# Two decoder layers: self and cross attention with top-2 mixture of experts

A Trainium2 kernel in raw Bass, and a series of changes to it. Each change is traced through the code, then its result is given.

The kernel runs two turns of a hardware loop, each taking two groups of four batch items through 32 attention steps: `stage` maps a step to its layer, group, self or cross attention, and batch item. PE computes a query-major score pass for the row maximum, a key-major pass with that maximum folded in through extra contraction rows, and the value products; DVE reduces and normalises, and ACT takes the exponentials and copies out of PSUM. In layer 1 a mask of -1e30 enters the scores, and `CE` weights masked keys separately for rows whose maximum is near -65504. The pieces of the first three expert blocks are spread by `moe_plan` over four slots per step, in the same piece order for every engine. Counting semaphores order everything, including the reuse of the eight PSUM banks.

## The inputs

The reference program's inputs, by name, type and shape:

~~~text
x: float32 [16, 128, 128]
ctx_1024: float32 [16, 128, 128]
mask_BxSxS_ik0: int32 [16, 128, 128]
mask_BxSxS2_if1: int32 [16, 128, 128]
L0_xattn_sa_wq: float32 [128, 128]
L0_xattn_sa_bq: float32 [128]
L0_xattn_sa_wk: float32 [128, 128]
L0_xattn_sa_bk: float32 [128]
L0_xattn_sa_wv: float32 [128, 128]
L0_xattn_sa_bv: float32 [128]
L0_xattn_sa_wo: float32 [128, 128]
L0_xattn_sa_bo: float32 [128]
L0_xattn_ca_wq: float32 [128, 128]
L0_xattn_ca_bq: float32 [128]
L0_xattn_ca_wk: float32 [128, 128]
L0_xattn_ca_bk: float32 [128]
L0_xattn_ca_wv: float32 [128, 128]
L0_xattn_ca_bv: float32 [128]
L0_xattn_ca_wo: float32 [128, 128]
L0_xattn_ca_bo: float32 [128]
L0_xattn_r_w: float32 [128, 8]
L0_xattn_r_b: float32 [8]
L0_xattn_e_w1: float32 [8, 128, 512]
L0_xattn_e_b1: float32 [8, 512]
L0_xattn_e_w2: float32 [8, 512, 128]
L0_xattn_e_b2: float32 [8, 128]
L0_xattn_n1_g: float32 [128]
L0_xattn_n1_b: float32 [128]
L0_xattn_n2_g: float32 [128]
L0_xattn_n2_b: float32 [128]
L0_xattn_n3_g: float32 [128]
L0_xattn_n3_b: float32 [128]
L1_xattn_norm1_w: float32 [128]
L1_xattn_norm2_w: float32 [128]
L1_xattn_norm3_w: float32 [128]
L1_xattn_sa_wq: float32 [128, 128]
L1_xattn_sa_wk: float32 [128, 128]
L1_xattn_sa_wv: float32 [128, 128]
L1_xattn_sa_wo: float32 [128, 128]
L1_xattn_ca_wq: float32 [128, 128]
L1_xattn_ca_wk: float32 [128, 128]
L1_xattn_ca_wv: float32 [128, 128]
L1_xattn_ca_wo: float32 [128, 128]
L1_xattn_gate_w: float32 [8, 128]
L1_xattn_exp_w1: float32 [8, 512, 128]
L1_xattn_exp_w2: float32 [8, 128, 512]
L1_xattn_sh_w1: float32 [512, 128]
L1_xattn_sh_w2: float32 [128, 512]
~~~

## The kernel

This version passes the check below. Parts that the changes do not touch are left out, as marked.

~~~python
from contextlib import ExitStack
import concourse.bass as bass
from concourse import mybir
F32 = mybir.dt.float32
F32R = mybir.dt.float32r
BF16 = mybir.dt.bfloat16
I32 = mybir.dt.int32
ALU = mybir.AluOpType
ACT = mybir.ActivationFunctionType
AX = mybir.AxisListType
B, S, D = 16, 128, 128
H, HD = 16, 8
E0, E1, HID = 8, 9, 512
NE = 8
GB = 4
GROUPS = B // GB
T = GB * S
HC = HID // 128
HALF = H // 2
SR = 32
KR = HALF * HD + SR
LSTEPS = 2 * GB
PHASES = 4
STEPS = PHASES * LSTEPS
TURNS = GROUPS // 2
SLOTS = 4
L0_SLOTS = 10
SCALE = float(HD) ** -0.5
EPS = 1e-5
NEG = -65504.0
BIG = 1e30
ROWS = ["sa_bv", "ca_bv", "sa_bo", "ca_bo", "n1_g", "n1_b", "n2_g", "n2_b", "n3_g", "n3_b"]
COLS = ["n1_g", "n1_b", "n2_g", "n2_b", "norm1_w", "norm2_w", "norm3_w"]
class Signal:
    def __init__(self, sem, per):
        self.sem, self.per = sem, per
    def at(self, turn, k):
        return turn * self.per + k
def moe_first(m):
    return sum((E0, E1)[j // 2] for j in range(m))
def moe_pieces(l):
    n = (E0, E1)[l]
    out = [("h", 0, c) for c in range(HC)]
    for e in range(1, n):
        h, y = [("h", e, c) for c in range(HC)], [("y", e - 1, b) for b in range(GB)]
# ... lines 46 to 50 left out
def moe_slots(m):
    first = SLOTS * (LSTEPS * (m + 1) + 1) + SLOTS - 1
    return first, (L0_SLOTS if m < 2 else SLOTS * (STEPS + 2) - first)
def moe_plan():
    plan = {}
    for m in range(3):
        ps = moe_pieces(m // 2)
        first, count = moe_slots(m)
        for i in range(count):
            lo, hi = (len(ps) * j // count for j in (i, i + 1))
            own = [("lg",)] * (i == 0) + [("le",)] * (i == 1) + ps[lo:hi]
            plan[first + i] = [(m, *x) for x in own]
    return plan
def two_layers(nc, x_tok, x_feat, ctx_feat, m_self, m_selfT, m_cross, m_crossT, att_w, w1_0, w2_0,
# ... lines 65 to 67 left out
    with ctx:
        def sb(name, shape, dt=F32):
            return ctx.enter_context(nc.sbuf_tensor(name, shape, dt))
        def sig(name, per):
            return Signal(ctx.enter_context(nc.semaphore(name)), per)
        WA = sb("WA", [128, 16, 128])
        W1 = [sb("W1a", [128, E0, HID]), sb("W1b", [128, E1, HID])]
        W2 = [sb("W2a", [128, E0, HC, D]), sb("W2b", [128, E1, HC, D])]
        GW = sb("GW", [128, 2, NE])
        RV = sb("RV", [128, len(ROWS) * D + NE])
        CV = sb("CV", [128, len(COLS)])
        CR = sb("CR", [128, 1])
        C64 = sb("C64", [64, 8])
        QB = sb("QB", [64, 4])
        B1 = sb("B1", [128, E0, HC])
        B2 = sb("B2", [NE, D])
        ID = sb("ID", [128, 128])
        IDB = sb("IDB", [128, 128], BF16)
        HM = sb("HM", [64, HALF])
        BEF = sb("BEF", [128, NE, NE])
        BS = sb("BS", [128, 2, D])
        EXPN = sb("EXPN", [128, 3])
        TICK = sb("TICK", [128, 4])
        Xin = sb("Xin", [128, GB, D])
        XFin = sb("XFin", [128, T])
        CF = [sb(f"CF{i}", [128, T]) for i in range(2)]
        X = [sb(f"X{i}", [128, GB, D]) for i in range(2)]
        XA = sb("XA", [128, T])
        XB = sb("XB", [128, T])
        XH = [sb(f"XH{i}", [128, T], F32R) for i in range(2)]
        XL = [sb(f"XL{i}", [128, T], F32R) for i in range(2)]
        XT = sb("XT", [128, 2, D])
        MI = sb("MI", [128, 2, GB, S], I32)
        MA = [sb(f"MA{i}", [128, 4, GB, S], BF16) for i in range(2)]
        MZ = sb("MZ", [128, 2, S])
        MF = sb("MF", [128, 2, GB, 4])
        K9 = sb("K9", [64, 2, 2, S])
        KX = [sb(f"KX{i}", [KR, H, S]) for i in range(3)]
        KB = sb("KB", [KR, H, S], BF16)
        Q9 = [sb(f"Q9{i}", [KR, 2, S]) for i in range(4)]
        QS = [sb(f"QS{i}", [KR, 2, S], BF16) for i in range(4)]
        VA = [sb(f"VA{i}", [128, H, HD + 1]) for i in range(4)]
        MX = sb("MX", [128, 2, H])
        SM = sb("SM", [128, 4, S], BF16)
        NM = sb("NM", [128, 2, 2, SR])
        PT = sb("PT", [128, 2, 4, S])
        CA = sb("CA", [128, 2, H])
        CE = sb("CE", [128, 2, H])
        OT = sb("OT", [128, 2, 4, S])
        CW = sb("CW", [128, 2, H, HD + 1])
        OW = sb("OW", [128, H, HD + 1])
        RS = sb("RS", [128, 2, H])
        AN = sb("AN", [128, 2, D])
        AT = sb("AT", [128, 2, S])
        RR = sb("RR", [128, 2, D])
        BN = sb("BN", [128, 2, 6])
        MV = sb("MV", [128, 2, 2])
        SQ = sb("SQ", [128, D])
        SS = sb("SS", [128, 2])
        RE = sb("RE", [128, 2])
        RD = sb("RD", [128, 2])
        YN = sb("YN", [128, 2, D])
        YG = sb("YG", [128, D])
        JB = sb("JB", [128, GB, 6])
        JM = sb("JM", [128, GB, 2])
        JS = sb("JS", [128, GB])
        JE = sb("JE", [128, GB])
        JD = sb("JD", [128, 2, GB])
        JT = sb("JT", [128, GB, D])
        WH = sb("WH", [128, 2, HID], F32R)
        WL = sb("WL", [128, 2, HID], F32R)
        HT = sb("HT", [128, 2, HC, T])
        LG = sb("LG", [128, GB, NE])
        LM = sb("LM", [128, GB])
        LZ = sb("LZ", [128, GB, NE])
        LE = sb("LE", [128, GB, NE])
        GT = sb("GT", [128, GB, NE, NE])
        EQ = sb("EQ", [128, GB, NE, NE])
        RK = sb("RK", [128, GB, NE])
        GE = sb("GE", [128, GB, NE])
        GS = sb("GS", [128, GB])
        GR = sb("GR", [128, GB])
        G = sb("G", [128, GB, NE])
        GTT = JT[0:NE]
        bank = [ctx.enter_context(nc.psum_tensor(f"bank{i}", [128, 512], F32)) for i in range(8)]
        OB, TB, MB, PB = bank[2:6]
        PK, PV, PQ = PB[0:64, 0:256], PB[:, 256:384], PB[0:64, 0:256]
        S1_TWO, S2_TWO = LSTEPS + 2, LSTEPS + 1
        def s1_bank(n, g):
            return bank[(0, 7)[g % 2]] if n < S1_TWO else bank[0]
        def s2_bank(n, g):
            return bank[(1, 6)[g % 2]] if n < S2_TWO else bank[1]
        def h_bank(m, e, c):
            return bank[(6, 0, 1, 2)[c] if m == 3 else (6, 7)[c % 2] if e == 0 else 6]
        def y_bank(m, e):
            return bank[(7, 3)[e % 2]] if m == 3 else bank[7]
# ... lines 164 to 176 left out
        EX = moe_first(4)
# ... lines 178 to 252 left out
        def row(name):
            i = ROWS.index(name)
            return RV[:, i * D:(i + 1) * D]
        def col(name):
            i = COLS.index(name)
            return CV[:, i:i + 1]
        def stage(n):
            ph, s = divmod(n, LSTEPS)
            return ph // 2, ph % 2, s // GB, s % GB
        def tok(t, b):
            return t[:, b * S:(b + 1) * S]
        def q_input(n):
            l, g, a, b = stage(n)
            return tok([[XFin, XB], [XA, XB]][l][a], b)
        def kv_input(n):
            l, g, a, b = stage(n)
            return tok(CF[g] if a else [XFin, XA][l], b)
        def hidden_done(m, k):
            return (hr, HC * E0 * (m % 2) + k) if m < 2 else (hs, HC * E1 * (m % 2) + k)
        plan = moe_plan()
        def pieces(n, g):
            return plan.get(SLOTS * n + g, ())
        def ends(n):
            return [m for m in range(2) if (sum(moe_slots(m)) - 1) // SLOTS == n]
# ... lines 277 to 280 left out
        def _(sp):
# ... lines 282 to 285 left out
            def x_load(g):
                sp.dma_start(Xin[:], x_tok[:, bass.ds(g * GB, GB), :]).then_inc(x_in.sem, 16)
            def xf_load(g):
                sp.dma_start(XFin[:], x_feat[:, bass.ds(g * T, T)]).then_inc(xf_in.sem, 16)
            def c_load(g, half):
                sp.dma_start(CF[half][:], ctx_feat[:, bass.ds(g * T, T)])\
                    .then_inc(c_in[half].sem, 16)
            def m_load(g, a):
                for i, m in enumerate(((m_self, m_selfT), (m_cross, m_crossT))[a]):
                    sp.dma_start(MI[:, i], m[:, bass.ds(g * GB, GB), :]).then_inc(m_in.sem, 16)
# ... lines 296 to 309 left out
            for l, (a, b) in enumerate(((w1_0, w2_0), (w1_1, w2_1))):
# ... lines 311 to 313 left out
                if l == 0:
                    c_load(1, 1)
            def turn(it, more):
                group = 2 * it
                sp.wait_ge(x0.sem, x0.at(it, 1))
# ... lines 319 to 350 left out
        N_CONST = 11
        @block.tensor
        def _(pe):
# ... lines 354 to 357 left out
            with pe.Fori(0, TURNS) as it:
                def w_of(n):
                    l, g, a, b = stage(n)
                    return (2 * l + a) * 4
                def proj_kv(n):
                    l, g, a, b = stage(n)
                    if l == 0 and a == 0 and b == 0:
                        pe.wait_ge(xf_in.sem, xf_in.at(it, 16 * (g + 1)))
                    if l == 0 and a == 1 and b == 0:
                        pe.wait_ge(c_in[g].sem, c_in[g].at(it, 16))
                    if l == 1 and a == 0 and b == 0:
                        pe.wait_ge(jxc.sem, jxc.at(it, g + 1))
                    if n:
                        pe.wait_ge(qs.sem, qs.at(it, n))
                    w = w_of(n)
                    for h in range(2):
                        pe.matmul(PK[:, h * S:(h + 1) * S], WA[:, w + 1, h * 64:h * 64 + 64],
                                  kv_input(n), start=True, stop=True)
                    pe.matmul(PV, kv_input(n), WA[:, w + 2, :], start=True, stop=True)\
                        .then_inc(pk.sem, 1)
                def proj_q(n):
                    l, g, a, b = stage(n)
                    pe.wait_ge(va.sem, va.at(it, n + 1))
                    if n - 2 >= N0:
                        pe.wait_ge(cw.sem, cw.at(it, n - 2 - N0 + 1))
                    if a == 1:
                        pe.wait_ge(xtc.sem, xtc.at(it, n - GB + 1))
                    w = w_of(n)
                    for h in range(2):
                        mm = pe.matmul(PQ[:, h * S:(h + 1) * S], WA[:, w, h * 64:h * 64 + 64],
                                       q_input(n), start=True, stop=True)
                    mm.then_inc(pq.sem, 1)
                def scores1(n, g):
                    l, gr_, a, b = stage(n)
                    if g == 0:
                        pe.wait_ge(kb.sem, kb.at(it, n + 1))
                        pe.wait_ge(qs.sem, qs.at(it, n + 1))
                        if n == 2 * LSTEPS or n == 3 * LSTEPS:
                            pe.wait_ge(ma.sem, ma.at(it, 2 * gr_ + 2))
                    q = 4 * n + g
                    free = q if n >= S1_TWO else q - 1
                    if free > 0:
                        pe.wait_ge(mx.sem, mx.at(it, free))
                    o = s1_bank(n, g)
                    pe.matmul(o[:], QS[n % 4][:, g // 2, :], KB[:, 4 * g:4 * g + 4, :],
                              start=True, stop=True).then_inc(s1.sem, 1)
                def shift_rows(n):
                    pe.wait_ge(nm.sem, nm.at(it, n + 1))
                    if n == 1:
                        pe.wait_ge(nmc.sem, nmc.at(it, 1))
                    if n == 2:
                        pe.wait_ge(atc.sem, atc.at(it, 1))
                    if n >= 3:
                        pe.wait_ge(xtc.sem, xtc.at(it, n - 2))
                    for h in range(2):
                        mm = pe.transpose(MB[0:SR, h * S:(h + 1) * S], NM[:, n % 2, h, :], ID[:])
                    mm.then_inc(nmt.sem, 1)
                def scores2(n, g):
                    l, gr_, a, b = stage(n)
                    q = 4 * n + g
                    if g == 0:
                        pe.wait_ge(kx.sem, kx.at(it, n + 1))
                        pe.wait_ge(nmc.sem, nmc.at(it, n + 1))
                    free = q if n >= S2_TWO else q - 1
                    if free > 0:
                        pe.wait_ge(ex.sem, ex.at(it, free))
                    o = s2_bank(n, g)
                    if l:
                        pe.matmul(o[:], IDB[:],
                                  MA[gr_][:, 2 * a + 1, b:b + 1, :].broadcast_to((128, 4, S)),
                                  start=True, stop=False, skip_group_check=True)
                    for j in range(4):
                        mm = pe.matmul(o[:, j * S:(j + 1) * S], KX[n % 3][:, 4 * g + j, :],
                                       Q9[n % 4][:, g // 2, :], start=not l, stop=True,
                                       skip_group_check=True)
                    mm.then_inc(s2.sem, 1)
                def values(n, g):
                    pe.wait_ge(ex.sem, ex.at(it, 4 * n + g + 1))
                    if g == 0:
                        pe.wait_ge(va.sem, va.at(it, n + 1))
                        if n:
                            pe.wait_ge(otc.sem, otc.at(it, n))
                    for j in range(4):
                        mm = pe.matmul(OB[32 * j:32 * j + HD + 1, g * S:(g + 1) * S],
                                       VA[n % 4][:, 4 * g + j, :], PT[:, g % 2, j, :],
                                       start=True, stop=True, skip_group_check=True)
                    mm.then_inc(av.sem, 1)
                def masked_values(n):
# ... lines 446 to 454 left out
                def token_major(n):
                    pe.wait_ge(otc.sem, otc.at(it, n + 1))
                    if n:
                        pe.wait_ge(rr.sem, rr.at(it, n))
                    for g in range(4):
                        mm = pe.transpose(TB[:, g * 128:(g + 1) * 128], OT[:, n % 2, g, :], ID[:])
                    mm.then_inc(ott.sem, 1)
# ... lines 462 to 468 left out
                def out_proj(n):
                    pe.wait_ge(atc.sem, atc.at(it, n + 1))
                    pe.matmul(TB[:, 0:128], AT[:, n % 2, :], WA[:, w_of(n) + 3, :],
                              start=True, stop=True).then_inc(zo.sem, 1)
                def feature_major(n):
                    pe.wait_ge(yn.sem, yn.at(it, n + 1))
# ... lines 475 to 479 left out
                def layer_input(m):
                    pe.wait_ge(jy.sem, jy.at(it, m + 1))
                    for b in range(GB):
                        mm = pe.transpose(bank[6][:, b * 128:(b + 1) * 128], JT[:, b, :], ID[:])
                    mm.then_inc(jxt.sem, 1)
                def logits(m):
                    l, g = divmod(m, 2)
                    pe.wait_ge(xl.sem, xl.at(it, (m + 1) * GB))
                    if m == 0:
                        pe.wait_ge(mx.sem, mx.at(it, 4 * S1_TWO))
                        pe.wait_ge(ex.sem, ex.at(it, 4 * S2_TWO))
                    else:
# ... lines 492 to 500 left out
                    if m == 3:
                        pe.wait_ge(mx.sem, mx.at(it, 4 * N))
                        pe.wait_ge(ex.sem, ex.at(it, 4 * N))
                        pe.wait_ge(otc.sem, otc.at(it, N))
# ... lines 505 to 541 left out
                def gates_back(m):
                    pe.wait_ge(gg.sem, gg.at(it, m + 1))
                    pe.wait_ge(acc.sem, acc.at(it, moe_first(m) + 1))
                    for b in range(GB):
                        mm = pe.transpose(bank[7][0:NE, b * 128:(b + 1) * 128], G[:, b, :], ID[:])
                    mm.then_inc(gtt.sem, 1)
                def gates_b2(m):
                    pe.wait_ge(gtc.sem, gtc.at(it, m + 1))
                    for b in range(GB):
                        mm = pe.matmul(bank[7][:, b * 128:(b + 1) * 128], GTT[:, b, :], B2[:],
                                       start=True, stop=True)
                    mm.then_inc(b2t.sem, 1)
                def experts(ps):
                    for m, kind, *at in ps:
                        if kind == "lg":
                            logits(m)
                        elif kind == "h":
                            hidden(m, *at)
                        elif kind == "y":
                            expert_out(m, *at)
                        elif kind == "gt":
                            gates_back(m)
                        elif kind == "b2":
                            gates_b2(m)
# ... lines 566 to 570 left out
                for g in range(4):
                    scores1(0, g)
                shift_rows(0)
                for n in range(N + 2):
                    on, more, last = n < N, n + 1 < N, 1 <= n <= N
                    if more:
                        scores1(n + 1, 0)
                    if on:
                        scores2(n, 0)
                    if last:
                        token_major(n - 1)
                    if more:
                        scores1(n + 1, 1)
                    experts(pieces(n, 0))
                    if on:
                        if n >= N0:
# ... lines 587 to 589 left out
                    if last:
                        heads_back(n - 1)
                    if more:
                        scores1(n + 1, 2)
                    experts(pieces(n, 1))
                    if n >= 2:
                        feature_major(n - 2)
                    if last:
                        out_proj(n - 1)
                    if on:
                        scores2(n, 2)
                        values(n, 1)
                    if n + 2 < N:
                        proj_q(n + 2)
                    if more:
                        scores1(n + 1, 3)
                    experts(pieces(n, 2))
                    for m in ends(n - 1):
                        layer_input(m)
                    if on:
                        scores2(n, 3)
                        values(n, 2)
                    if more:
                        shift_rows(n + 1)
                    if n + 3 < N:
                        proj_kv(n + 3)
                    experts(pieces(n, 3))
                    if on:
                        values(n, 3)
                experts(alone)
                pe.wait_ge(acc.sem, acc.at(it, EX))
        @block.scalar
        def _(act):
            act.wait_ge(w_in.sem, 16 * N_CONST)
            act.wait_ge(c_zero.sem, 1)
            for a in range(2):
                for h in range(2):
                    act.activation(QB[:, 2 * a + h:2 * a + h + 1], C64[:, 4 * a + h:4 * a + h + 1],
                                   ACT.Copy, scale=SCALE).then_inc(c_qb.sem, 1)
            act.activation(CR[:], col("norm1_w"), ACT.Copy, scale=float(D) ** 0.5)\
                .then_inc(c_qb.sem, 1)
            act.wait_ge(c_qb.sem, 5)
            with act.Fori(0, TURNS) as it:
                def queries(n):
                    l, g, a, b = stage(n)
                    act.wait_ge(pq.sem, pq.at(it, n + 1))
                    if l == 0:
                        for h in range(2):
                            i = act.activation(Q9[n % 4][0:64, h, :], PQ[:, h * S:(h + 1) * S],
                                               ACT.Identity, scale=SCALE,
                                               bias=QB[:, 2 * a + h:2 * a + h + 1])
                    else:
                        i = act.activation(Q9[n % 4][0:64, :, :].rearrange("p h t -> p (h t)"), PQ,
                                           ACT.Copy, scale=SCALE)
                    i.then_inc(q9.sem, 1)
                    act.wait_ge(q9.sem, q9.at(it, n + 1))
                    act.activation(QS[n % 4][0:64, :, :], Q9[n % 4][0:64, :, :], ACT.Copy)\
                        .then_inc(qs.sem, 1)
                def exps(n, g):
                    act.wait_ge(s2.sem, s2.at(it, 4 * n + g + 1))
                    act.activation(PT[:, g % 2], s2_bank(n, g)[:], ACT.Exp).then_inc(ex.sem, 1)
                def shift_copy(n):
                    act.wait_ge(nmt.sem, nmt.at(it, n + 1))
                    act.activation(Q9[n % 4][64:96, :, :],
                                   MB[0:SR, 0:2 * S].rearrange("p (h t) -> p h t", h=2),
                                   ACT.Copy).then_inc(nmc.sem, 1)
                    if n >= N0:
                        act.wait_ge(ca.sem, ca.at(it, n - N0 + 1))
                        act.activation(CE[:, n % 2], CA[:, n % 2], ACT.Exp).then_inc(ce.sem, 1)
                def values_copy(n):
                    act.wait_ge(av.sem, av.at(it, 4 * n + 4))
                    act.activation(OT[:, n % 2].rearrange("p g t -> p (g t)"), OB[:],
                                   ACT.Copy).then_inc(otc.sem, 1)
                def heads_copy(n):
                    act.wait_ge(ant.sem, ant.at(it, n + 1))
                    act.activation(AT[:, n % 2, :], MB[:, 0:128], ACT.Copy).then_inc(atc.sem, 1)
# ... lines 666 to 676 left out
                def split_weights(x):
# ... lines 678 to 682 left out
                    act.activation(WH[:, x % 2], W1[m // 2][:, x - moe_first(m)], ACT.Copy)\
                        .then_inc(wh.sem, 1)
                def experts(ps):
                    for m, kind, *at in ps:
                        if kind == "le":
                            act.wait_ge(lz.sem, lz.at(it, m + 1))
                            act.activation(LE[:], LZ[:], ACT.Exp).then_inc(le.sem, 1)
                        elif kind == "gt":
                            act.wait_ge(gtt.sem, gtt.at(it, m + 1))
                            act.activation(GTT[:].rearrange("p b t -> p (b t)"), bank[7][0:NE, :],
                                           ACT.Copy).then_inc(gtc.sem, 1)
                        elif kind == "h":
                            e, c = at
                            act.wait_ge(ht.sem, ht.at(it, HC * (moe_first(m) + e) + c + 1))
                            if m < 2:
                                act.activation(HT[:, e % 2, c, :], h_bank(m, e, c)[:], ACT.Relu,
                                               bias=B1[:, e, c:c + 1]).then_inc(hr.sem, 1)
                            else:
                                act.activation(HT[:, e % 2, c, :], h_bank(m, e, c)[:], ACT.Tanh,
                                               scale=0.5).then_inc(th.sem, 1)
                            if c == 0 and moe_first(m) + e + 1 < EX:
                                split_weights(moe_first(m) + e + 1)
# ... lines 705 to 707 left out
                for n in range(N + 2):
                    if n == GB:
                        split_weights(0)
                    on, more, last = n < N, n + 1 < N, 1 <= n <= N
                    if last:
                        values_copy(n - 1)
                    if on:
                        exps(n, 0)
                    experts(pieces(n, 0))
                    if last:
                        heads_copy(n - 1)
                    if on:
                        exps(n, 1)
                    experts(pieces(n, 1))
                    if n >= 2:
                        norm_scale(n - 2)
                    if on:
                        exps(n, 2)
                    experts(pieces(n, 2))
                    for m in ends(n - 1):
                        act.wait_ge(jxt.sem, jxt.at(it, m + 1))
                        act.activation(XA[:], bank[6][:], ACT.Copy, scale=CR[:])\
                            .then_inc(jxc.sem, 1)
                    if n + 2 < N:
                        queries(n + 2)
                    if on:
                        exps(n, 3)
                    if more:
                        shift_copy(n + 1)
                    experts(pieces(n, 3))
                experts(alone)
        @block.vector
        def _(dve):
            dve.memset(NM[:], 0.0)
            dve.memset(OB[:], 0.0)
            for t in Q9:
                dve.memset(t[64:96], 0.0)
            for t in VA:
                dve.memset(t[:, :, HD:HD + 1], 1.0)
            for t in QS:
                i = dve.memset(t[64:96], 0.0)
            i.then_inc(c_zero.sem, 1)
            dve.wait_ge(kx_ones.sem, 16 * 3)
            dve.tensor_copy(KB[64:96], KX[0][64:96]).then_inc(kb_ones.sem, 1)
            dve.wait_ge(w_in.sem, 16 * N_CONST)
            dve.tensor_tensor(BS[:, 0], row("n1_b"), row("ca_bo"), ALU.add).then_inc(c_bs.sem, 1)
            dve.tensor_copy(BS[:, 1], row("n2_b")).then_inc(c_bs.sem, 1)
            with dve.Fori(0, TURNS) as it:
                def keys_values(n):
                    l, g, a, b = stage(n)
                    dve.wait_ge(pk.sem, pk.at(it, n + 1))
                    if n >= 2:
                        dve.wait_ge(kx.sem, kx.at(it, n - 1))
                    if l == 0:
                        for h in range(2):
                            i = dve.tensor_scalar(K9[:, n % 2, h, :], PK[:, h * S:(h + 1) * S],
                                                  C64[:, 4 * a + 2 + h:4 * a + 3 + h], None, ALU.add)
                    else:
                        i = dve.tensor_copy(K9[:, n % 2].rearrange("p h t -> p (h t)"), PK)
                    i.then_inc(k9.sem, 1)
                    v = PV.rearrange("p (h d) -> p h d", h=H)
                    if l == 0:
                        i = dve.tensor_tensor(VA[n % 4][:, :, 0:HD], v,
                                              row(("sa_bv", "ca_bv")[a]).rearrange(
                                                  "p (h d) -> p h d", h=H), ALU.add)
                    else:
                        i = dve.tensor_copy(VA[n % 4][:, :, 0:HD], v)
                    i.then_inc(va.sem, 1)
                def keys_bf16(n):
                    dve.wait_ge(kx.sem, kx.at(it, n + 1))
                    dve.tensor_copy(KB[0:64], KX[n % 3][0:64]).then_inc(kb.sem, 1)
                def row_max(n, g):
                    dve.wait_ge(s1.sem, s1.at(it, 4 * n + g + 1))
                    l, gr_, a, b = stage(n)
                    if l == 0:
                        i = dve.tensor_reduce(MX[:, n % 2, 4 * g:4 * g + 4],
                                              s1_bank(n, g)[:].rearrange("p (j k) -> p j k", j=4),
                                              AX.X, ALU.max)
                    else:
                        dve.tensor_copy(TICK[:, 3:4], CV[:, 0:1])
                        for j in range(4):
                            h = 4 * g + j
                            i = dve.tensor_tensor_reduce(SM[:, j], s1_bank(n, g)[:, j * S:(j + 1) * S],
                                                         MA[gr_][:, 2 * a, b], 1.0, -BIG, ALU.add,
                                                         ALU.max, accum_out=MX[:, n % 2, h:h + 1])
                    i.then_inc(mx.sem, 1)
                def shift(n):
                    l, g, a, b = stage(n)
                    dve.wait_ge(mx.sem, mx.at(it, 4 * n + 4))
                    src = MX[:, n % 2].rearrange("p (a h) -> p a h", a=2)
                    dst = NM[:, n % 2, :, 0:HALF]
                    if l == 0:
                        dve.tensor_scalar(dst, src, -1.0, None, ALU.mult).then_inc(nm.sem, 1)
                    else:
                        dve.tensor_scalar(dst, src, MF[:, a, b, 3:4], -1.0, ALU.max, ALU.mult)\
                            .then_inc(nm.sem, 1)
                        dve.wait_ge(nm.sem, nm.at(it, n + 1))
                        dve.tensor_scalar(CA[:, n % 2].rearrange("p (a h) -> p a h", a=2), dst,
                                          NEG, 0.0, ALU.add, ALU.min).then_inc(ca.sem, 1)
                def mask_ones(n):
                    l, g, a, b = stage(n)
                    dve.tensor_scalar(MZ[:, n % 2], MA[g][:, 2 * a + 1, b], 0.0, None, ALU.is_lt)\
                        .then_inc(mz.sem, 1)
                def masked_sum(n):
# ... lines 812 to 814 left out
                    c = CE[:, n % 2].rearrange("p (h o) -> p h o", o=1)\
                        .broadcast_to((128, H, HD + 1))
                    dve.tensor_tensor(CW[:, n % 2],
                                      PB[:, 0:H * (HD + 1)].rearrange("p (h d) -> p h d", h=H),
                                      c, ALU.mult).then_inc(cw.sem, 1)
                def normalise(n):
                    dve.wait_ge(ott.sem, ott.at(it, n + 1))
                    o = TB[:].rearrange("p (h r) -> p h r", h=H)
                    if n >= N0:
                        m = n - N0
                        dve.wait_ge(cw.sem, cw.at(it, m + 1))
                        dve.tensor_tensor(OW[:], o[:, :, 0:HD + 1], CW[:, n % 2], ALU.add)\
                            .then_inc(ow.sem, 1)
                        dve.wait_ge(ow.sem, ow.at(it, m + 1))
# ... lines 829 to 831 left out
                    dve.wait_ge(rs.sem, rs.at(it, n + 1))
                    r = RS[:, n % 2].rearrange("p (h o) -> p h o", o=1).broadcast_to((128, H, HD))
                    dve.tensor_tensor(AN[:, n % 2].rearrange("p (h d) -> p h d", h=H),
                                      o[:, :, 0:HD], r, ALU.mult).then_inc(an.sem, 1)
# ... lines 836 to 884 left out
                def per_batch(t):
                    return t.rearrange("p (b o) -> p b o", o=1).broadcast_to((128, GB, D))
                def junction_stats(m):
# ... lines 888 to 891 left out
                    dve.wait_ge(jb.sem, jb.at(it, m + 1))
                    dve.tensor_copy(TICK[:, 2:3], JB[:, 0, 0:1])
                    for b in range(GB):
                        i = dve.bn_aggr(JM[:, b], JB[:, b])
                    i.then_inc(jm.sem, 1)
                def junction_norm(m):
# ... lines 898 to 903 left out
                    for step, (dst, a, b, op) in enumerate((
                            (JT, JT, "n3_g", ALU.mult), (X[m], JT, "n3_b", ALU.add),
                            (JT, X[m], None, ALU.mult))):
                        b = X[m][:] if b is None else row(b).rearrange("p (o d) -> p o d", o=1)\
                            .broadcast_to((128, GB, D))
                        dve.tensor_tensor(dst[:], a[:], b, op).then_inc(jt.sem, 1)
                        dve.wait_ge(jt.sem, jt.at(it, 4 * m + step + 2))
                    dve.tensor_reduce(JS[:], JT[:], AX.X, ALU.add).then_inc(js.sem, 1)
                def junction_rms(m):
                    dve.wait_ge(jd.sem, jd.at(it, 2 * m + 2))
                    dve.wait_ge(js.sem, js.at(it, m + 1))
                    dve.tensor_tensor(JT[:], X[m][:], per_batch(JD[:, 1]), ALU.mult)\
                        .then_inc(jy.sem, 1)
                def rank(m):
                    dve.wait_ge(lgt.sem, lgt.at(it, m + 1))
                    lgp = bank[7][:, 0:GB * NE].rearrange("p (b e) -> p b e", b=GB)
                    if m < 2:
                        rb = RV[:, len(ROWS) * D:].rearrange("p (o e) -> p o e", o=1)
                        i = dve.tensor_tensor(LG[:], lgp, rb.broadcast_to((128, GB, NE)), ALU.add)
                    else:
                        i = dve.tensor_copy(LG[:], lgp)
                    i.then_inc(lg.sem, 1)
                    dve.wait_ge(lg.sem, lg.at(it, m + 1))
                    dve.tensor_reduce(LM[:], LG[:], AX.X, ALU.max).then_inc(lm.sem, 1)
                    shape = (128, GB, NE, NE)
                    other = LG[:].rearrange("p b (o j) -> p b o j", o=1).broadcast_to(shape)
                    own = LG[:].rearrange("p b (i o) -> p b i o", o=1).broadcast_to(shape)
                    dve.tensor_tensor(GT[:], other, own, ALU.is_gt)
                    i = dve.tensor_tensor(EQ[:], other, own, ALU.is_equal)
                    i.then_inc(lgr.sem, 1)
                    dve.wait_ge(lm.sem, lm.at(it, m + 1))
                    lmb = LM[:].rearrange("p (b o) -> p b o", o=1).broadcast_to((128, GB, NE))
                    dve.tensor_tensor(LZ[:], LG[:], lmb, ALU.subtract).then_inc(lz.sem, 1)
                    dve.wait_ge(lgr.sem, lgr.at(it, 4 * m + 1))
                    bef = BEF[:].rearrange("p i j -> p (i j)").rearrange("p (o k) -> p o k", o=1)
                    eq = EQ[:].rearrange("p b i j -> p b (i j)")
                    dve.tensor_tensor(eq, eq, bef.broadcast_to((128, GB, NE * NE)), ALU.mult)\
                        .then_inc(lgr.sem, 1)
                    dve.wait_ge(lgr.sem, lgr.at(it, 4 * m + 2))
                    dve.tensor_tensor(GT[:], GT[:], EQ[:], ALU.add).then_inc(lgr.sem, 1)
                    dve.wait_ge(lgr.sem, lgr.at(it, 4 * m + 3))
                    dve.tensor_reduce(RK[:], GT[:], AX.X, ALU.add).then_inc(lgr.sem, 1)
                def gates(m):
                    dve.wait_ge(lgr.sem, lgr.at(it, 4 * m + 4))
                    dve.wait_ge(le.sem, le.at(it, m + 1))
                    dve.scalar_tensor_tensor(GE[:], RK[:], 1.5, LE[:], ALU.is_lt, ALU.mult)\
                        .then_inc(ge.sem, 1)
                    dve.wait_ge(ge.sem, ge.at(it, m + 1))
                    dve.tensor_reduce(GS[:], GE[:], AX.X, ALU.add).then_inc(gs.sem, 1)
                    dve.wait_ge(gs.sem, gs.at(it, m + 1))
                    dve.reciprocal(GR[:], GS[:]).then_inc(gr.sem, 1)
                    dve.wait_ge(gr.sem, gr.at(it, m + 1))
                    grb = GR[:].rearrange("p (b o) -> p b o", o=1).broadcast_to((128, GB, NE))
                    dve.scalar_tensor_tensor(G[:], GE[:], (1.0, 0.5)[m // 2], grb, ALU.mult,
                                             ALU.mult).then_inc(gg.sem, 1)
                def add_expert(m, e):
# ... lines 960 to 966 left out
                    else:
                        dve.wait_ge(acc.sem, acc.at(it, x))
                    if e == NE:
                        dve.scalar_tensor_tensor(X[g][:].rearrange("p b d -> p (b d)"), y[:], 0.5,
                                                 X[g][:].rearrange("p b d -> p (b d)"), ALU.mult,
                                                 ALU.add).then_inc(acc.sem, 1)
                        return
                    for b in range(GB):
# ... lines 975 to 977 left out
                    i.then_inc(acc.sem, 1)
                def experts(ps):
                    for m, kind, *at in ps:
                        if kind == "lg":
                            rank(m)
                        elif kind == "le":
                            gates(m)
                        elif kind == "h" and m >= 2:
                            e, c = at
                            k = HC * (E1 * (m % 2) + e) + c + 1
                            dve.wait_ge(th.sem, th.at(it, k))
                            dve.scalar_tensor_tensor(HT[:, e % 2, c, :], HT[:, e % 2, c, :], 1.0,
                                                     h_bank(m, e, c)[:], ALU.add, ALU.mult)\
                                .then_inc(hs.sem, 1)
                        elif kind == "y" and at[1] == GB - 1:
                            add_expert(m, at[0])
                        elif kind == "b2":
                            dve.wait_ge(b2t.sem, b2t.at(it, m + 1))
                            dve.wait_ge(acc.sem, acc.at(it, moe_first(m) + 1))
                            x = X[m][:].rearrange("p b d -> p (b d)")
                            dve.tensor_tensor(x, bank[7][:], x, ALU.add).then_inc(xb2.sem, 1)
                            dve.wait_ge(xb2.sem, xb2.at(it, m + 1))
                keys_values(0)
# ... lines 1001 to 1048 left out
        def _(pool):
# ... lines 1050 to 1054 left out
            with pool.Fori(0, TURNS) as it:
# ... lines 1056 to 1075 left out
                def junction_root(src, eps, m, k):
                    pool.tensor_tensor(JE[:], src, EXPN[:, eps:eps + 1].broadcast_to((128, GB)),
                                       ALU.add).then_inc(je.sem, 1)
                    pool.wait_ge(je.sem, je.at(it, 2 * m + k + 1))
                    pool.tensor_tensor(JD[:, k], JE[:], EXPN[:, 0:1].broadcast_to((128, GB)),
                                       ALU.pow).then_inc(jd.sem, 1)
                def affine(n):
# ... lines 1083 to 1086 left out
                    pool.wait_ge(yg.sem, yg.at(it, n + 1))
                    pool.tensor_tensor(X[g][:, b], YG[:], BS[:, a], ALU.add).then_inc(xg.sem, 1)
                def low_input(n):
                    l, g, a, b = stage(n)
                    pool.wait_ge(xtc.sem, xtc.at(it, n + 1))
                    pool.tensor_tensor(tok(XL[g], b), XT[:, n % 2], tok(XH[g], b).bitcast(F32),
                                       ALU.subtract).then_inc(xl.sem, 1)
                def low_weights(x):
                    m = max(j for j in range(4) if moe_first(j) <= x)
                    pool.wait_ge(wh.sem, wh.at(it, x + 1))
                    pool.tensor_tensor(WL[:, x % 2], W1[m // 2][:, x - moe_first(m)],
                                       WH[:, x % 2].bitcast(F32), ALU.subtract)\
                        .then_inc(wl.sem, 1)
                def experts(ps):
                    for m, kind, *at in ps:
                        x = moe_first(m) + at[0] + 1 if kind == "h" and at[1] == 0 else EX
                        if x < EX:
                            low_weights(x)
                def group_masks(g, a):
                    pool.wait_ge(m_in.sem, m_in.at(it, 32 * (2 * g + a + 1)))
                    pool.tensor_tensor(TICK[:, 0:1], EXPN[:, 0:1], EXPN[:, 0:1], ALU.mult)
                    pool.tensor_scalar(MA[g][:, 2 * a:2 * a + 2].rearrange("p m b t -> p (m b t)"),
                                       MI[:].rearrange("p m b t -> p (m b t)"), 0.0, -BIG,
                                       ALU.is_equal, ALU.mult).then_inc(ma.sem, 1)
                bo = row("sa_bo").rearrange("p (o d) -> p o d", o=1).broadcast_to((128, GB, D))
                def layer0_input(g):
                    pool.wait_ge(x_in.sem, x_in.at(it, 16 * (g + 1)))
                    pool.wait_ge(out_done[g].sem, out_done[g].at(it, 16))
                    pool.tensor_tensor(X[g][:], Xin[:], bo, ALU.add).then_inc(x0.sem, 1)
                spread(0)
                spread(1)
# ... lines 1118 to 1152 left out
def kernel(**inputs):
# ... lines 1154 to 1198 left out
    for name, v in arrays.items():
        v = c(v)
        feed[name] = v
        args.append(nc.dram_tensor(name, v.shape, mybir.dt.from_np(v.dtype),
                                   kind="ExternalInput").ap())
    out = nc.dram_tensor("out", (S, B, D), F32, kind="ExternalOutput").ap()
# ... lines 1205 to 1208 left out
~~~

## The check

Each version is built for the chip and then run in the instruction-level simulator with its race detector on. The run must end, and the outputs must be finite and agree with the reference within bounds. A version can fail by a data race (a PSUM bank conflict among them), a semaphore race, a deadlock, NaN or inf, wrong values, a read of memory that it has not written, or a refusal by the build. The simulator fills memory that was never written with NaN and refuses most reads of bytes that still belong to an earlier tile.

## Change 1, to the kernel above

~~~diff
--- before.py
+++ after.py
@@ -24,7 +24,7 @@
 STEPS = PHASES * LSTEPS
 TURNS = GROUPS // 2
 SLOTS = 4
-L0_SLOTS = 10
+L0_SLOTS = 11
 SCALE = float(HD) ** -0.5
 EPS = 1e-5
 NEG = -65504.0
@@ -87,7 +87,7 @@
         BEF = sb("BEF", [128, NE, NE])
         BS = sb("BS", [128, 2, D])
         EXPN = sb("EXPN", [128, 3])
-        TICK = sb("TICK", [128, 4])
+        TICK = sb("TICK", [128, 3])
         Xin = sb("Xin", [128, GB, D])
         XFin = sb("XFin", [128, T])
         CF = [sb(f"CF{i}", [128, T]) for i in range(2)]
@@ -108,7 +108,6 @@
         QS = [sb(f"QS{i}", [KR, 2, S], BF16) for i in range(4)]
         VA = [sb(f"VA{i}", [128, H, HD + 1]) for i in range(4)]
         MX = sb("MX", [128, 2, H])
-        SM = sb("SM", [128, 4, S], BF16)
         NM = sb("NM", [128, 2, 2, SR])
         PT = sb("PT", [128, 2, 4, S])
         CA = sb("CA", [128, 2, H])
@@ -609,11 +608,11 @@
                     if on:
                         scores2(n, 3)
                         values(n, 2)
-                    if more:
-                        shift_rows(n + 1)
                     if n + 3 < N:
                         proj_kv(n + 3)
                     experts(pieces(n, 3))
+                    if more:
+                        shift_rows(n + 1)
                     if on:
                         values(n, 3)
                 experts(alone)
@@ -732,9 +731,9 @@
                         queries(n + 2)
                     if on:
                         exps(n, 3)
+                    experts(pieces(n, 3))
                     if more:
                         shift_copy(n + 1)
-                    experts(pieces(n, 3))
                 experts(alone)
         @block.vector
         def _(dve):
@@ -778,19 +777,9 @@
                     dve.tensor_copy(KB[0:64], KX[n % 3][0:64]).then_inc(kb.sem, 1)
                 def row_max(n, g):
                     dve.wait_ge(s1.sem, s1.at(it, 4 * n + g + 1))
-                    l, gr_, a, b = stage(n)
-                    if l == 0:
-                        i = dve.tensor_reduce(MX[:, n % 2, 4 * g:4 * g + 4],
-                                              s1_bank(n, g)[:].rearrange("p (j k) -> p j k", j=4),
-                                              AX.X, ALU.max)
-                    else:
-                        dve.tensor_copy(TICK[:, 3:4], CV[:, 0:1])
-                        for j in range(4):
-                            h = 4 * g + j
-                            i = dve.tensor_tensor_reduce(SM[:, j], s1_bank(n, g)[:, j * S:(j + 1) * S],
-                                                         MA[gr_][:, 2 * a, b], 1.0, -BIG, ALU.add,
-                                                         ALU.max, accum_out=MX[:, n % 2, h:h + 1])
-                    i.then_inc(mx.sem, 1)
+                    dve.tensor_reduce(MX[:, n % 2, 4 * g:4 * g + 4],
+                                      s1_bank(n, g)[:].rearrange("p (j k) -> p j k", j=4),
+                                      AX.X, ALU.max).then_inc(mx.sem, 1)
                 def shift(n):
                     l, g, a, b = stage(n)
                     dve.wait_ge(mx.sem, mx.at(it, 4 * n + 4))
~~~

The change takes layer 1's row maximum in row_max by one tensor_reduce over unmasked scores, drops SM and a TICK column, moves shift_rows and shift_copy behind the step's last expert pieces, and sets L0_SLOTS to 11. Two things are to be checked: whether every layer 1 row keeps a nonzero softmax sum from PT and CE, and whether the reordered nmt and nmc waits can all be met.

`scores1` puts only `QS` times `KB` into `s1_bank(n, g)`, so layer 1's `MX` now has the size of an ordinary score whatever the mask holds. `shift` makes `NM` minus the larger of `MX` and `MF[:, a, b, 3:4]`, hence at most minus `MX`. `CA` adds `NEG` to that, giving about -65504 or less, and its exponential `CE` is 0 in fp32. `CE` can be nonzero only where `NM` is near 65504 or above, which in the kernel above takes a row with every key masked: the `CA`, `CE` and `CW` path serves those rows.

`scores2` adds -1e30 at each masked key, so all 128 `PT` values of such a row are 0 as well. The ones column of `VA` sums to 0, `CW` adds 0, and the normalising factor `RS` becomes infinite.

PE issues the slot 3 pieces and then `shift_rows(n + 1)`; ACT issues the same pieces and then `shift_copy(n + 1)`. `scores2(n + 1, 0)`, which needs `nmc`, comes a step later, so those waits are met. `normalise` then multiplies 0 by infinity.

Verdict: it produces NaN or inf.

Result: the version produced NaN or inf.

~~~text
NonfiniteError: RS has 16384 nonfinite elements, 100%
~~~

## Change 2, to the kernel above

~~~diff
--- before.py
+++ after.py
@@ -87,7 +87,7 @@
         BEF = sb("BEF", [128, NE, NE])
         BS = sb("BS", [128, 2, D])
         EXPN = sb("EXPN", [128, 3])
-        TICK = sb("TICK", [128, 4])
+        TICK = sb("TICK", [128, 3])
         Xin = sb("Xin", [128, GB, D])
         XFin = sb("XFin", [128, T])
         CF = [sb(f"CF{i}", [128, T]) for i in range(2)]
@@ -108,7 +108,6 @@
         QS = [sb(f"QS{i}", [KR, 2, S], BF16) for i in range(4)]
         VA = [sb(f"VA{i}", [128, H, HD + 1]) for i in range(4)]
         MX = sb("MX", [128, 2, H])
-        SM = sb("SM", [128, 4, S], BF16)
         NM = sb("NM", [128, 2, 2, SR])
         PT = sb("PT", [128, 2, 4, S])
         CA = sb("CA", [128, 2, H])
@@ -399,8 +398,12 @@
                     if free > 0:
                         pe.wait_ge(mx.sem, mx.at(it, free))
                     o = s1_bank(n, g)
+                    if l:
+                        pe.matmul(o[:], IDB[:],
+                                  MA[gr_][:, 2 * a, b:b + 1, :].broadcast_to((128, 4, S)),
+                                  start=True, stop=False, skip_group_check=True)
                     pe.matmul(o[:], QS[n % 4][:, g // 2, :], KB[:, 4 * g:4 * g + 4, :],
-                              start=True, stop=True).then_inc(s1.sem, 1)
+                              start=not l, stop=True, skip_group_check=True).then_inc(s1.sem, 1)
                 def shift_rows(n):
                     pe.wait_ge(nm.sem, nm.at(it, n + 1))
                     if n == 1:
@@ -609,11 +612,11 @@
                     if on:
                         scores2(n, 3)
                         values(n, 2)
-                    if more:
-                        shift_rows(n + 1)
                     if n + 3 < N:
                         proj_kv(n + 3)
                     experts(pieces(n, 3))
+                    if more:
+                        shift_rows(n + 1)
                     if on:
                         values(n, 3)
                 experts(alone)
@@ -732,9 +735,9 @@
                         queries(n + 2)
                     if on:
                         exps(n, 3)
+                    experts(pieces(n, 3))
                     if more:
                         shift_copy(n + 1)
-                    experts(pieces(n, 3))
                 experts(alone)
         @block.vector
         def _(dve):
@@ -778,19 +781,9 @@
                     dve.tensor_copy(KB[0:64], KX[n % 3][0:64]).then_inc(kb.sem, 1)
                 def row_max(n, g):
                     dve.wait_ge(s1.sem, s1.at(it, 4 * n + g + 1))
-                    l, gr_, a, b = stage(n)
-                    if l == 0:
-                        i = dve.tensor_reduce(MX[:, n % 2, 4 * g:4 * g + 4],
-                                              s1_bank(n, g)[:].rearrange("p (j k) -> p j k", j=4),
-                                              AX.X, ALU.max)
-                    else:
-                        dve.tensor_copy(TICK[:, 3:4], CV[:, 0:1])
-                        for j in range(4):
-                            h = 4 * g + j
-                            i = dve.tensor_tensor_reduce(SM[:, j], s1_bank(n, g)[:, j * S:(j + 1) * S],
-                                                         MA[gr_][:, 2 * a, b], 1.0, -BIG, ALU.add,
-                                                         ALU.max, accum_out=MX[:, n % 2, h:h + 1])
-                    i.then_inc(mx.sem, 1)
+                    dve.tensor_reduce(MX[:, n % 2, 4 * g:4 * g + 4],
+                                      s1_bank(n, g)[:].rearrange("p (j k) -> p j k", j=4),
+                                      AX.X, ALU.max).then_inc(mx.sem, 1)
                 def shift(n):
                     l, g, a, b = stage(n)
                     dve.wait_ge(mx.sem, mx.at(it, 4 * n + 4))
~~~

The change adds layer 1's mask to the scores by an IDB matmul in scores1, reduces every layer with tensor_reduce, drops SM, and moves shift_rows and shift_copy behind the last expert pieces. Two things are to be checked: whether the mask and score matmuls accumulate in s1_bank with MA ready under the ma wait, and whether PE and ACT meet nmt and nmc in compatible order.

In layer 1 the `IDB` matmul has `start=True` and writes all 512 columns of `o[:]` on 128 partitions; the score matmul writes the same area with `start=not l`, False. By the Trainium skill's PSUM page the first sets the has_written bits and the second adds where they are set. Both follow the `mx` wait that frees the bank, matmuls complete in program order, and only the second increments `s1`, so `tensor_reduce` reads score plus mask. The `ma` wait asks for 2 at n = 16 and 4 at n = 24; `group_masks` adds one per group and attention, so `MA[gr_]` is written.

`shift_rows(n + 1)` waits for `nm`, which rests on `scores1(n + 1, 3)`, issued earlier in step n. Ahead of it now stands `proj_kv(n + 3)`, whose `qs` count comes from `queries(n + 2)`, which ACT issues before `exps(n, 3)`. The slot 3 pieces precede `shift_rows` on PE and `shift_copy` on ACT alike, and `scores2(n + 1, 0)` asks for `nmc` one step later. None of these waits needs work queued behind it.

Verdict: it passes the check.

Result: the version passed the check.

## Change 3, to the kernel above

~~~diff
--- before.py
+++ after.py
@@ -87,7 +87,7 @@
         BEF = sb("BEF", [128, NE, NE])
         BS = sb("BS", [128, 2, D])
         EXPN = sb("EXPN", [128, 3])
-        TICK = sb("TICK", [128, 4])
+        TICK = sb("TICK", [128, 3])
         Xin = sb("Xin", [128, GB, D])
         XFin = sb("XFin", [128, T])
         CF = [sb(f"CF{i}", [128, T]) for i in range(2)]
@@ -784,7 +784,7 @@
                                               s1_bank(n, g)[:].rearrange("p (j k) -> p j k", j=4),
                                               AX.X, ALU.max)
                     else:
-                        dve.tensor_copy(TICK[:, 3:4], CV[:, 0:1])
+                        dve.tensor_copy(TICK[:, 1:2], MX[:, n % 2, 4 * g:4 * g + 1])
                         for j in range(4):
                             h = 4 * g + j
                             i = dve.tensor_tensor_reduce(SM[:, j], s1_bank(n, g)[:, j * S:(j + 1) * S],
~~~

The change narrows TICK to three columns and makes the small copy ahead of layer 1's tensor_tensor_reduce loop read MX and write TICK[:, 1:2], instead of reading CV and writing column 3. Two things are to be checked: whether the read of MX is ordered against the accum_out writes before and after it, and whether every other access of TICK[:, 1:2] is ordered with this write.

Layer 1 begins at n = 16, where `row_max(16, 0)` waits for `s1` at 65 and then copies `MX[:, 0, 0:1]` into `TICK[:, 1:2]`. The values it reads were written two steps earlier, and `shift(n - 2)` waited for their `mx` count, so the side before the copy is ordered. Behind the copy comes the loop's first instruction, j = 0 and h = 0, with `accum_out=MX[:, n % 2, h:h + 1]`: the very column just read. The copy carries no `then_inc`, and no wait stands between the two; the `s1` wait concerns PE. Nothing that the race detector counts orders the write behind the read.

`TICK[:, 1:2]` fits in three columns, and the other printed writes of `TICK` take columns 0 and 2. `row_max`'s next copy into column 1 waits for `s1`, whose matmul waits for `mx` with `free = q`, so its own repeated copies are ordered through PE.

VectorE's queue is strict FIFO, which fixes the order of issue; the detector does not take that as synchronisation and asks for a wait that covers the copy, or an explicit drain, between the two.

Verdict: it fails with a data race.

Result: the version failed with a data race.

~~~text
RaceCondition: Single-core race (core 0)
WRITE(MX) without proper synchronization with prior op READ(MX) which is DVE instruction #327, but this WRITE is only synchronized with DVE instructions through #324.
Prior Instruction I-7443 : DVE TensorCopy wait:S[s1]>=R[DVE_tmp_7440] out=[dt.float32@TICK_set+1:[[3, 128], [1, 1]]] in=[dt.float32@MX_set:[[32, 128], [1, 1]]] 
Current Instruction I-7444 : DVE TENSOR_TENSOR_REDUCE_ADD_MAX out=[dt.bfloat16@SM_set:[[512, 128], [1, 128]], dt.float32@MX_set:[[32, 128], [1, 1]]] in=[dt.float32@bank0_set:[[512, 128], [1, 128]], dt.bfloat16@MA0_set:[[2048, 128], [1, 128]], -1000000000000000000000000000000, 1] isa_opcode=174 verify=True op_name=TENSOR_TENSOR_REDUCE_ADD_MAX rd1_en=True subdim=0 shape=CustomDveShape.TTSS imm2=0.0 row=1 perf_max=0 stateful=False 
~~~
